# A change to a kernel

A Trainium2 kernel in Tile for eight cores. Each change is traced through the code before it is run; then its result is given, and at the end why.

## The inputs

From the reference program:

~~~python
kernel_name = 'mk_adaln_ffn_d2_seqx_r8_23f270'
~~~

The reference program's inputs, by name, type and shape, before any split over the cores:

~~~text
x: bfloat16 [2, 512, 128]
cond_1024: bfloat16 [2, 128]
mask_Bx1x1xS_ff0: bfloat16 [2, 1, 1, 512]
L0_cond_c_attn_w: bfloat16 [128, 384]
L0_cond_c_attn_b: bfloat16 [384]
L0_cond_c_proj_w: bfloat16 [128, 128]
L0_cond_c_proj_b: bfloat16 [128]
L0_cond_uk_w: bfloat16 [128, 128]
L0_cond_uk_b: bfloat16 [128]
L0_cond_uv_w: bfloat16 [128, 128]
L0_cond_uv_b: bfloat16 [128]
L0_ffn_expert_tokens: bfloat16 [8, 128]
L0_ffn_W1: bfloat16 [8, 128, 512]
L0_ffn_b1: bfloat16 [8, 512]
L0_ffn_W2: bfloat16 [8, 512, 512]
L0_ffn_b2: bfloat16 [8, 512]
L0_ffn_W3: bfloat16 [8, 512, 128]
L0_ffn_b3: bfloat16 [8, 128]
L1_cond_weight: bfloat16 [1, 128, 128, 1]
L1_ffn_gate_w: bfloat16 [128, 8]
L1_ffn_c_fc: bfloat16 [8, 128, 512]
L1_ffn_fc_bias: bfloat16 [8, 1, 512]
L1_ffn_c_proj: bfloat16 [8, 512, 128]
L1_ffn_proj_bias: bfloat16 [8, 1, 128]
~~~

## The kernel

This version passes the check below. Lines that stand in the diff are not repeated here, as marked.

~~~python
import concourse.bass as bass
import concourse.tile as tile
from concourse import mybir
F32 = mybir.dt.float32
BF = mybir.dt.bfloat16
ALU = mybir.AluOpType
AF = mybir.ActivationFunctionType
AX = mybir.AxisListType
NEG = -30000.0
SQ8 = 8.0 ** 0.5
CAP = 320.0
def input_shard_spec():
    return {
        "x": ("core_a", None, None),
        "cond_1024": ("core_a", None),
        "mask_Bx1x1xS_ff0": ("core_a", None, None, None),
        "L0_cond_uk_w": (("core_b", "hbm"), None),
        "L0_cond_uv_w": (("core_b", "hbm"), None),
        "L0_cond_uk_b": (("core_b", "hbm"),),
        "L0_cond_uv_b": (("core_b", "hbm"),),
    }
# ... lines 22 to 28 stand in the diff
    with tc.sbuf_pool(name="c", bufs=1) as cp, tc.sbuf_pool(name="w", bufs=3) as wp, \
            tc.psum_pool(name="ps", bufs=1) as pp:
        def T(shape, dt, name):
            return cp.tile(shape, dt, name=name)
        def S1(shape=(128, 512), dt=F32):
            return pp.tile(list(shape), dt, name="s1", tag="s1", bufs=3)
        def S2(shape=(128, 512), dt=F32):
            return pp.tile(list(shape), dt, name="s2", tag="s2", bufs=2)
        def MM(shape=(128, 512), dt=F32):
            return pp.tile(list(shape), dt, name="mm", tag="mm", bufs=2)
        x_sb = T([128, 4, 128], BF, "x_sb")
# ... lines 40 to 50 stand in the diff
        SP.dma_start(out=ukb, in_=ins["L0_cond_uk_b"][:].unsqueeze(0))
        SP.dma_start(out=uk[:, 1], in_=ins["L0_cond_uv_w"][:, :])
        SP.dma_start(out=uvb, in_=ins["L0_cond_uv_b"][:].unsqueeze(0))
# ... lines 54 to 70 stand in the diff
        POOL.memset(warm[:], 0.0)
        ACT.activation(out=warm[:], in_=warm[:], func=AF.Exp)
        POOL.memset(onesb[:, 0:128], 1.0)
        POOL.affine_select(out=idb[:], in_=onesb[:, 0:128], pattern=[[-1, 128]], compare_op=ALU.is_equal,
                           fill=0.0, base=0, channel_multiplier=1)
# ... lines 76 to 82 stand in the diff
        zer = T([128, 128], BF, "zer")
# ... lines 84 to 94 stand in the diff
        bm = T([128, 4], F32, "bm")
        DVE.memset(bm[:], 0.0)
        for a in range(4):
            DVE.memset(bm[32 * a:32 * a + 32, a:a + 1], 1.0)
        pid = DVE.partition_id()
        jj = pid % 4
        msel = T([128, 4, 4, 32], BF, "msel")
        DVE.memset(msel[:], 0.0)
        Va = T([128, 4, 4, 9], BF, "Va")
        DVE.memset(Va[:], 1.0)
        onef = T([1, 128], F32, "onef")
        DVE.memset(onef[:], 1.0)
        tri = T([128, 128], BF, "tri")
        POOL.affine_select(out=tri[:], in_=zer[:], pattern=[[-1, 128]], compare_op=ALU.is_ge,
                           fill=NEG, base=0, channel_multiplier=1)
        bdv = T([4, 4, 9], BF, "bdv")
        POOL.affine_select(out=bdv[:], in_=onesb[0:4, 0:36].rearrange("p (a d) -> p a d", a=4),
                           pattern=[[-1, 4], [0, 9]], compare_op=ALU.is_equal, fill=0.0, base=0,
# ... lines 113 to 118 stand in the diff
        POOL.dma_start(out=ball[0:8, :], in_=ins["L0_ffn_b1"][:, :])
        POOL.dma_start(out=ball[8:16, :], in_=ins["L0_ffn_b2"][:, :])
        POOL.dma_start(out=ball[16:24, :], in_=ins["L1_ffn_fc_bias"][:, 0, :])
        POOL.dma_start(out=pbr, in_=ins["L0_cond_c_proj_b"][:].unsqueeze(0))
        et = T([8, 128], BF, "et")
        POOL.dma_start(out=et[:], in_=ins["L0_ffn_expert_tokens"][:, :])
        b3 = T([8, 128], BF, "b3")
        POOL.dma_start(out=b3[:], in_=ins["L0_ffn_b3"][:, :])
        w1c = T([128, 128], BF, "w1c")
        POOL.dma_start(out=w1c[:], in_=ins["L1_cond_weight"][0, :, :, 0])
# ... lines 129 to 134 stand in the diff
        fb1 = T([128, 4, 512], BF, "fb1")
        POOL.memset(fb1[:], 0.0)
        POOL.dma_start(out=fb1[0:1], in_=ins["L1_ffn_fc_bias"].rearrange("(e t) o d -> o e t d", t=2)[:, :, 0])
# ... lines 138 to 164 stand in the diff
        def mine(ap):
            return ap.rearrange("p (g a d) -> p g a d", g=4, a=4)[:, bass.ds(jj, 1)].rearrange("p o a d -> p (o a) d")
        keep_warm(4)
        xT = T([128, 512], BF, "xT")
        xt_v = xT.rearrange("p (i k) -> p k i", k=4)
        xa_p, xb_p = S1((128, 2, 128), BF), S2((128, 2, 128), BF)
        for k in range(4):
            PE.transpose((xa_p, xb_p)[k // 2][:, k % 2], x_sb[:, k], idb[:])
        DVE.tensor_copy(out=xt_v[:, 0:2], in_=xa_p[:])
        ACT.copy(out=xt_v[:, 2:4], in_=xb_p[:])
        DVE.tensor_copy(out=wkp[:, :, 1:9], in_=mine(wa[:, 128:256]))
        DVE.tensor_copy(out=ar4[:, 1, :, 1:9], in_=mine(ba[:, 128:256]))
        DVE.tensor_copy(out=ar4[:, 0, :, 1:9], in_=mine(ba[:, 0:128]))
# ... lines 178 to 185 stand in the diff
        bc_p = MM()
        PE.matmul(bc_p[:, 0:1], lhsT=arow[:, 1], rhs=onesb[0:1, 0:1], start=True, stop=True)
        PE.matmul(bc_p[:, 1:2], lhsT=arow[:, 0], rhs=onesb[0:1, 0:1], start=True, stop=True)
        bcol = T([128, 2], F32, "bcol")
# ... lines 190 to 196 stand in the diff
        def kz(a):
            DVE.tensor_scalar(out=KZ[:, a], in0=KT[:], scalar1=bm[:, a:a + 1], scalar2=None, op0=ALU.mult)
        DVE.tensor_scalar(out=KT[:, 0:256], in0=k_p[0][:], scalar1=bcol[:, 0:1], scalar2=None, op0=ALU.add)
        ACT.activation(out=KT[:, 256:512], in_=k_p[1][:], func=AF.Identity, bias=bcol[:, 0:1])
        ACT.activation(out=Q1[:, 384:512], in_=q_p[:, 384:512], func=AF.Identity, bias=bcol[:, 1:2])
        ACT.activation(out=Q1[:, 0:384], in_=q_p[:, 0:384], func=AF.Identity, bias=bcol[:, 1:2])
        kz(0)
        kz(1)
        kz(2)
        m1 = T([128, 4, 4], F32, "m1")
        PT = T([128, 4, 4, 4, 128], BF, "PT")
        PI = T([4, 4, 128], BF, "PI")
        O = T([128, 4, 4, 8], F32, "O")
        OS = T([32, 2, 4, 128], F32, "OS")
        rec = T([128, 4, 4], F32, "rec")
        ic = T([128, 4], BF, "ic")
        kim = T([128, 4], BF, "kim")
        vim = T([4, 4, 9], BF, "vim")
        sim = T([128, 16], F32, "sim")
        UN = {3: [[0], [1], [2], [3]], 2: [[0], [1], [2], [3]], 1: [[0, 1], [2, 3]], 0: [[0, 1, 2, 3]]}
        def qsl(qb):
            return slice(128 * qb, 128 * qb + 128)
        def p1(qb, u):
            w, hs = 128 * (qb + 1), UN[qb][u]
            s_p = S1()
            for i, a in enumerate(hs):
                dg = s_p[:, w * i + w - 128:w * i + w]
                PE.matmul(dg, lhsT=idb[:], rhs=tri[:], start=i == 0, stop=False)
                if qb:
                    PE.matmul(s_p[:, w * i:w * i + w - 128], lhsT=Q1[:, qsl(qb)], rhs=KZ[:, a, 0:w - 128],
                              start=False, stop=False)
                PE.matmul(dg, lhsT=Q1[:, qsl(qb)], rhs=KZ[:, a, qsl(qb)], start=False, stop=i == len(hs) - 1)
            DVE.tensor_reduce(out=m1[:, qb, hs[0]:hs[-1] + 1], in_=s_p[:, 0:w * len(hs)].rearrange("p (h k) -> p h k", k=w),
                              axis=AX.X, op=ALU.max)
        def mx(qb):
            DVE.tensor_tensor(out=msel[:, qb, :, 0:1], in0=m1[:, qb].unsqueeze(2), in1=sim[:, 4 * qb:4 * qb + 4].unsqueeze(2),
                              op=ALU.max)
        q2m, q2s, ops = {}, {}, {}
        def q2(qb):
            mm = q2m[qb] = MM()
            PE.matmul(mm[:, 0:128], lhsT=wqp.rearrange("p a r -> p (a r)"), rhs=xT[:, qsl(qb)], start=True, stop=False)
            PE.matmul(mm[:, 0:128], lhsT=msel[:, qb].rearrange("p a r -> p (a r)"), rhs=idb[:], start=False, stop=True)
            q2s[qb] = wp.tile([128, 128], BF, name="q2")
            if qb > 1:
                ACT.activation(out=q2s[qb][:], in_=mm[:, 0:128], func=AF.Identity, bias=bcol[:, 1:2])
            else:
                DVE.tensor_scalar(out=q2s[qb][:], in0=mm[:, 0:128], scalar1=bcol[:, 1:2], scalar2=None, op0=ALU.add)
        def pi(qb):
            mm = q2m[qb]
            PE.matmul(mm[0:4, 128:256], lhsT=kim[:], rhs=q2s[qb][:], start=True, stop=True)
            ACT.activation(out=PI[:, qb], in_=mm[0:4, 128:256], func=AF.Exp, scale=1.0 / SQ8)
        def p2(qb, u):
            w, hs = 128 * (qb + 1), UN[qb][u]
            s_p = S2()
            for i, a in enumerate(hs):
                for kb in range(qb, -1, -1):
                    dst = s_p[:, w * i + 128 * kb:w * i + 128 * kb + 128]
                    if kb == qb:
                        PE.matmul(dst, lhsT=tri[:], rhs=idb[:], start=i == 0, stop=False)
                    PE.matmul(dst, lhsT=KZ[:, a, qsl(kb)], rhs=q2s[qb][:], start=False,
                              stop=kb == 0 and i == len(hs) - 1)
            ACT.activation(out=PT[:, qb, hs[0]:hs[-1] + 1, 0:qb + 1],
                           in_=s_p[:, 0:w * len(hs)].rearrange("p (h k q) -> p h k q", h=len(hs), q=128),
                           func=AF.Exp, scale=1.0 / SQ8)
        def av(qb):
            mm = ops[qb] = MM()
            PE.matmul(mm[:, 0:36], lhsT=PI[:, qb], rhs=vim.rearrange("p a d -> p (a d)"), start=True, stop=False)
            for a in range(4):
# ... lines 265 to 270 stand in the diff
            DVE.tensor_mul(out=O[:, qb], in0=o3[:, :, 0:8], in1=rec[:, qb].unsqueeze(2).to_broadcast([128, 4, 8]))
        def flip(qb, eng):
            f_p = S1((32, 128))
            PE.transpose(f_p[:], O[:, qb].rearrange("p a d -> p (a d)"), idf[:])
            src = f_p.rearrange("p (i j) -> p j i", j=4).unsqueeze(1).to_broadcast([32, 2, 4, 32])
            if eng is DVE:
                DVE.tensor_copy(out=OS[:, :, :, 32 * qb:32 * qb + 32], in_=src)
            else:
                ACT.copy(out=OS[:, :, :, 32 * qb:32 * qb + 32], in_=src)
        def image_a():
            uT_p = S2((128, 2, 32), BF)
            for t in range(2):
                PE.transpose(uT_p[:, t], uk[:, t], idb[0:32, 0:32])
            ic_p = MM()
            PE.matmul(ic_p[:, 0:4], lhsT=img, rhs=onesb[0:1, 0:4], start=True, stop=True)
            ACT.copy(out=ic[:], in_=ic_p[:, 0:4])
            ACT.copy(out=ukp[:, :, 1:9], in_=uT_p[:, 0].rearrange("p (a d) -> p a d", a=4))
            ACT.copy(out=uvp[:, :, 0:8], in_=uT_p[:, 1].rearrange("p (a d) -> p a d", a=4))
            ACT.copy(out=ar4[:, 2, :, 1:9], in_=ukb.rearrange("p (a d) -> p a d", a=4))
            ACT.copy(out=uvr[:, :, 0:8], in_=uvb.rearrange("p (a d) -> p a d", a=4))
        def image_b():
            mm = MM()
            PE.matmul(mm[:, 4:8], lhsT=ukp.rearrange("p a r -> p (a r)"), rhs=ic[:], start=True, stop=False)
            PE.matmul(mm[:, 4:8], lhsT=arow[:, 2], rhs=onesb[0:1, 0:4], start=False, stop=True)
            PE.matmul(mm[0:4, 8:44], lhsT=ic[:], rhs=uvp.rearrange("p a d -> p (a d)"), start=True, stop=False)
            PE.matmul(mm[0:4, 8:44], lhsT=onesb[0:1, 0:4], rhs=uvr.rearrange("p a d -> p (a d)"), start=False, stop=True)
            DVE.tensor_mul(out=kim[:], in0=mm[:, 4:8], in1=bm[:])
            DVE.tensor_mul(out=vim[:], in0=mm[0:4, 8:44].rearrange("p (a d) -> p a d", a=4), in1=bdv[:])
        def image_c():
            mm = MM()
            for qb in range(4):
                PE.matmul(mm[:, 4 * qb:4 * qb + 4], lhsT=Q1[:, qsl(qb)], rhs=kim[:], start=True, stop=True)
            ACT.copy(out=sim[:], in_=mm[:, 0:16])
        def vproj():
            v_p = S2()
            for k in range(4):
                vv = v_p[:, 32 * k:32 * k + 32]
# ... lines 308 to 332 stand in the diff
        p1(3, 3)
        image_c()
        mx(3)
# ... lines 336 to 440 stand in the diff
            PE.matmul(sc_p[:], lhsT=onef[:], rhs=WE[0:1, 2], start=False, stop=True)
            top = T([128, 8], F32, "top")
            DVE.max(out=top[:], in_=sc_p[:])
            DVE.tensor_scalar(out=w0[:], in0=sc_p[:], scalar1=top[:, 1:2], scalar2=0.5, op0=ALU.is_ge, op1=ALU.mult)
        def gate_c():
            w0T_p = MM((8, 128))
            PE.transpose(w0T_p[:], w0[:], idf[:])
            w0T = T([8, 128], BF, "w0T")
            DVE.tensor_copy(out=w0T[:], in_=w0T_p[:])
            xb_p = MM((128, 128))
            PE.matmul(xb_p[:], lhsT=w0T[:], rhs=b3[:], start=True, stop=False)
            PE.matmul(xb_p[:], lhsT=xTo[:], rhs=idb[:], start=False, stop=True)
            DVE.tensor_copy(out=acc[:], in_=xb_p[:])
        xTo = T([128, 128], BF, "xTo")
        DVE.tensor_copy(out=xTo[:], in_=xt_v[:, bass.ds(jj, 1)].rearrange("p j i -> p (j i)"))
        def hidden(p, brow, name):
            tmp = wp.tile([128, 4, 128], F32, name="tmp")
            DVE.tensor_add(out=tmp[:], in0=p[:], in1=bT[:, brow].unsqueeze(2).to_broadcast([128, 4, 128]))
            h = wp.tile([128, 4, 128], BF, name=name)
# ... lines 460 to 478 stand in the diff
                PE.matmul(y_p[:], lhsT=h2s[e][:, k], rhs=W3[:, e, k], start=k == 0, stop=k == 3)
            if e >= 6:
                DVE.scalar_tensor_tensor(out=acc[:], in0=y_p[:], scalar=w0[:, e:e + 1], in1=acc[:],
                                         op0=ALU.mult, op1=ALU.add)
            else:
                yw = wp.tile([128, 128], F32, name="yw")
                ACT.activation(out=yw[:], in_=y_p[:], func=AF.Identity, scale=w0[:, e:e + 1])
# ... lines 486 to 492 stand in the diff
        mid0(1)
        gate_c()
        down0(0)
        up0(3)
        MAT = T([128, 2, 4, 128], BF, "MAT")
        for e in range(2, 8):
            mid0(e)
# ... lines 500 to 507 stand in the diff
                wmT = T([128, 128], F32, "wmT")
                ACT.copy(out=wmT[:], in_=wmT_p[:])
            if e == 5:
                DVE.tensor_scalar(out=MAT[:, 0], in0=tbl[:, bass.ds(3 - jj, 4)], scalar1=sel[:, 0:1], scalar2=sel[:, 1:2],
                                  op0=ALU.mult, op1=ALU.add)
                DVE.tensor_scalar(out=MAT[:, 1], in0=tbl[:, bass.ds(3 - jj, 4)], scalar1=sel[:, 1:2], scalar2=None,
                                  op0=ALU.mult)
            if e == 7:
                gb = [S1((128, 4, 128)), S1((128, 4, 128))]
                for t in range(2):
                    for c in range(4):
# ... lines 519 to 532 stand in the diff
            if e % 2 == 0:
                if g_p is None:
                    g_p = S1((128, 4, 128))
                    for c in range(4):
                        PE.matmul(g_p[:, c], lhsT=fb1[:, e // 2].rearrange("o (m c) -> o c m", c=4)[:, c],
                                  rhs=e0[:], start=c == 0, stop=False)
                for c in range(4):
                    PE.matmul(g_p[:, c], lhsT=f1v[:, c], rhs=xcb[:], start=False, stop=c == 3)
                gs[e] = wp.tile([128, 4, 128], BF, name="h1")
                ACT.activation(out=gs[e][:], in_=g_p[:], func=AF.Gelu)
            else:
                g_p = S1((128, 4, 128))
# ... lines 545 to 553 stand in the diff
            y1 = y1s[pair][:, 0 if first else 1]
            y1s[e, "y"] = y1
            PE.matmul(y1, lhsT=e0[:], rhs=pb1[:, e], start=True, stop=False)
# ... lines 557 to 562 stand in the diff
        DVE.max(out=tp1[:], in_=lg_p[:])
        M = T([128, 16], BF, "M")
        DVE.tensor_scalar(out=M[:, 0:8], in0=lg_p[:], scalar1=tp1[:, 0:1], scalar2=None, op0=ALU.is_ge)
        DVE.scalar_tensor_tensor(out=M[:, 8:16], in0=lg_p[:], scalar=tp1[:, 1:2], in1=M[:, 0:8],
                                 op0=ALU.is_ge, op1=ALU.subtract)
        G = T([128, 8, 16], BF, "G")
        with tc.collective(replica_groups=[list(range(8))], shared_outs=[G[:]], sems=1) as cc:
# ... lines 570 to 628 stand in the diff
            inc = cc.remote_dma_broadcast_einops(ev[:], fin[:], remote_sem=recv, repeat="R p f -> S p R f")
            cc.wait_inc(recv, inc, acquire=[ev[:]])
        SP.dma_start(out=outs[0].rearrange("b (i j) d -> i b (j d)", j=4),
                     in_=ev.rearrange("p (b j) d -> p b (j d)", b=2))
~~~

## The check

Each version is built for the chip and then run in the instruction-level simulator with its race detector on. The run must end, and the outputs must be finite and agree with the reference within bounds. A version can fail by a data race, a semaphore race, a deadlock, NaN or inf, wrong values, a read of memory that it has not written, or a refusal by the build. The simulator fills memory that was never written with NaN and refuses most reads of bytes that still belong to an earlier tile. Tile gives a tile its slot at its first write; tiles of one tag take their slots in the order in which the code first writes them, while other ready work may be reordered; a deadlock over slots is found when the kernel is built. The race detector takes semaphore waits and drains, with what follows from them, as order. Queue order serves between TensorE's matmuls and transposes, except in the row-tile case below; on another engine it does not order a compute instruction's write after an earlier compute instruction's read, whatever the distance. It also counts as data races, when nothing orders them, two engines on one PSUM bank and 32-partition quadrant, reads included; two matmuls from different row tiles of one tiling mode into one bank and quadrant; and two Pool instructions in which different Q7 cores both read or both write the same 16 partitions, the cores being counted from each operand's start partition. A wait on an engine's compute instruction covers its earlier compute instructions. Most reads of SBUF or PSUM bytes last written under another tensor's name are refused, padding included.

## Change 1, to the kernel above

~~~diff
--- before.py
+++ after.py
@@ -22,7 +22,7 @@
 def kernel(tc, ins, outs):
     nc = tc.nc
     with tc.manual_schedule(engines={mybir.EngineType.PE, mybir.EngineType.Activation, mybir.EngineType.DVE,
-                                    mybir.EngineType.Pool}):
+                                    mybir.EngineType.Pool, mybir.EngineType.SP}):
         _kernel(tc, nc, ins, outs)
 def _kernel(tc, nc, ins, outs):
     PE, ACT, DVE, POOL, SP = nc.tensor, nc.scalar, nc.vector, nc.gpsimd, nc.sync
@@ -40,11 +40,13 @@
         SP.dma_start(out=x_sb[:], in_=ins["x"][0].rearrange("(p k) d -> p k d", k=4))
         wa = T([128, 384], BF, "wa")
         SP.dma_start(out=wa[:], in_=ins["L0_cond_c_attn_w"][:, :])
-        rows = T([1, 1408], BF, "rows")
+        rows = T([1, 896], BF, "rows")
+        mrow = T([128, 512], BF, "mrow")
+        DVE.memset(mrow[:], 0.0)
         ba, img, ukb, uvb = rows[:, 0:384], rows[:, 384:512], rows[:, 512:544], rows[:, 544:576]
-        pbr, mrow = rows[:, 768:896], rows[:, 896:1408]
+        pbr = rows[:, 768:896]
         SP.dma_start(out=ba, in_=ins["L0_cond_c_attn_b"][:].unsqueeze(0))
-        SP.dma_start(out=mrow, in_=ins["mask_Bx1x1xS_ff0"][0, 0])
+        SP.dma_start(out=mrow[0:1], in_=ins["mask_Bx1x1xS_ff0"][0, 0])
         SP.dma_start(out=img, in_=ins["cond_1024"][:, :])
         uk = T([32, 2, 128], BF, "uk")
         SP.dma_start(out=uk[:, 0], in_=ins["L0_cond_uk_w"][:, :])
@@ -54,17 +56,16 @@
         W1 = T([128, 8, 512], BF, "W1")
         W2 = T([128, 8, 4, 512], BF, "W2")
         W3 = T([128, 8, 4, 128], BF, "W3")
-        for e in range(8):
+        def load0(e):
             SP.dma_start(out=W1[:, e], in_=ins["L0_ffn_W1"][e])
             w2 = ins["L0_ffn_W2"][e].rearrange("(p k) n -> p k n", k=4)
             SP.dma_start(out=W2[:, e, 0:2], in_=w2[:, 0:2])
             SP.dma_start(out=W2[:, e, 2:4], in_=w2[:, 2:4])
             SP.dma_start(out=W3[:, e], in_=ins["L0_ffn_W3"][e].rearrange("(p k) n -> p k n", k=4))
+        for e in range(6):
+            load0(e)
         F1 = T([128, 8, 512], BF, "F1")
         F2 = T([128, 8, 4, 128], BF, "F2")
-        for e in range(8):
-            SP.dma_start(out=F1[:, e], in_=ins["L1_ffn_c_fc"][e])
-            SP.dma_start(out=F2[:, e], in_=ins["L1_ffn_c_proj"][e].rearrange("(p k) n -> p k n", k=4))
         onesb = T([128, 512], BF, "onesb")
         idb = T([128, 128], BF, "idb")
         warm = T([1, 8], F32, "warm")
@@ -76,7 +77,8 @@
         DVE.memset(onesb[:, 128:512], 1.0)
         wqp = T([128, 4, 32], BF, "wqp")
         wkp = T([128, 4, 32], BF, "wkp")
-        arow = T([1, 4, 128], BF, "arow")
+        arow = T([1, 3, 128], BF, "arow")
+        am = T([128, 4, 32], BF, "am")
         ukp = T([128, 4, 32], BF, "ukp")
         uvp = T([128, 4, 9], BF, "uvp")
         uvr = T([1, 4, 9], BF, "uvr")
@@ -84,11 +86,12 @@
         DVE.memset(wqp[:], 0.0)
         DVE.memset(wkp[:], 0.0)
         DVE.memset(arow[:], 0.0)
+        DVE.memset(am[:], 0.0)
         DVE.memset(zer[:], 0.0)
         ar4 = arow.rearrange("o t (a r) -> o t a r", a=4)
         DVE.memset(ar4[:, 0, :, 9:10], 1.0)
         DVE.memset(ar4[:, 1:3, :, 0:1], -1.0)
-        DVE.memset(ar4[:, 3, :, 9:10], SQ8)
+        DVE.memset(am[0:1, :, 9:10], SQ8)
         DVE.memset(ukp[:], 0.0)
         DVE.memset(uvp[:], 0.0)
         DVE.memset(uvr[:], 1.0)
@@ -113,6 +116,17 @@
                            channel_multiplier=1)
         idf = T([128, 128], F32, "idf")
         POOL.tensor_copy(out=idf[:], in_=idb[:])
+        cst = T([128, 3, 8], F32, "cst")
+        POOL.memset(cst[:], 0.0)
+        POOL.memset(cst[:, 0, 4:8], 1.0)
+        POOL.memset(cst[:, 1, 0:4], 1.0)
+        POOL.memset(cst[0:64, 2, 4:8], 1.0)
+        POOL.memset(cst[64:128, 2, 0:4], 1.0)
+        perm = T([128, 2, 2, 64], BF, "perm")
+        for u in range(2):
+            for d in range(2):
+                POOL.tensor_copy(out=perm[:, u, d].rearrange("q (g p) -> q g p", g=4),
+                                 in_=idb.rearrange("q (g u p) -> q g u p", g=4, u=2)[:, :, u])
         wpj = T([128, 128], BF, "wpj")
         POOL.dma_start(out=wpj[:], in_=ins["L0_cond_c_proj_w"][:, :])
         ball = T([24, 512], BF, "ball")
@@ -129,6 +143,17 @@
         gw = T([128, 8], BF, "gw")
         POOL.dma_start(out=gw[:], in_=ins["L1_ffn_gate_w"][:, :])
         gwf = T([128, 8], F32, "gwf")
+        wm = T([128, 128], F32, "wm")
+        tbl = T([128, 7, 128], BF, "tbl")
+        ob3 = onesb[:, 0:384].rearrange("p (t i) -> p t i", t=3)
+        POOL.affine_select(out=tbl[:, 0:3], in_=ob3, pattern=[[0, 3], [1, 128]], compare_op=ALU.is_ge,
+                           fill=0.0, base=0, channel_multiplier=-1)
+        POOL.affine_select(out=tbl[:, 3:7], in_=onesb.rearrange("p (t i) -> p t i", t=4), pattern=[[0, 4], [1, 128]],
+                           compare_op=ALU.is_gt, fill=0.0, base=0, channel_multiplier=-1)
+        mh = T([128, 1], F32, "mh")
+        POOL.memset(mh[:], -0.5)
+        POOL.tensor_copy(out=gwf[:], in_=gw[:])
+        POOL.tensor_mul(out=wm[:], in0=wm[:], in1=w1c[:])
         pb1 = T([128, 8, 128], BF, "pb1")
         POOL.memset(pb1[:], 0.0)
         POOL.dma_start(out=pb1[0:1], in_=ins["L1_ffn_proj_bias"].rearrange("e o d -> o e d"))
@@ -138,27 +163,8 @@
         e0 = T([128, 128], BF, "e0")
         POOL.memset(e0[:], 0.0)
         POOL.memset(e0[0:1], 1.0)
-        tbl = T([128, 7, 128], BF, "tbl")
-        ob3 = onesb[:, 0:384].rearrange("p (t i) -> p t i", t=3)
-        POOL.affine_select(out=tbl[:, 0:3], in_=ob3, pattern=[[0, 3], [1, 128]], compare_op=ALU.is_ge,
-                           fill=0.0, base=0, channel_multiplier=-1)
-        POOL.affine_select(out=tbl[:, 3:7], in_=onesb.rearrange("p (t i) -> p t i", t=4), pattern=[[0, 4], [1, 128]],
-                           compare_op=ALU.is_gt, fill=0.0, base=0, channel_multiplier=-1)
-        cst = T([128, 3, 8], F32, "cst")
-        POOL.memset(cst[:], 0.0)
-        POOL.memset(cst[:, 0, 4:8], 1.0)
-        POOL.memset(cst[:, 1, 0:4], 1.0)
-        POOL.memset(cst[0:64, 2, 4:8], 1.0)
-        POOL.memset(cst[64:128, 2, 0:4], 1.0)
-        perm = T([128, 2, 2, 64], BF, "perm")
-        for u in range(2):
-            for d in range(2):
-                POOL.tensor_copy(out=perm[:, u, d].rearrange("q (g p) -> q g p", g=4),
-                                 in_=idb.rearrange("q (g u p) -> q g u p", g=4, u=2)[:, :, u])
-        mh = T([128, 1], F32, "mh")
-        POOL.memset(mh[:], -0.5)
-        POOL.tensor_copy(out=gwf[:], in_=gw[:])
         dum = pp.tile([128, 512], F32, name="dum", tag="dum", bufs=1)
+        sel = T([128, 3], F32, "sel")
         def keep_warm(n, cols=512):
             for _ in range(n):
                 PE.matmul(dum[:, 0:cols], lhsT=onesb[:, 0:128], rhs=onesb[:, 0:cols], start=True, stop=True)
@@ -178,8 +184,8 @@
         DVE.tensor_copy(out=wqp[:, :, 1:9], in_=mine(wa[:, 0:128]))
         k_p = [S1((128, 256)), S2((128, 256))]
         for t in range(2):
-            PE.matmul(k_p[t][:], lhsT=arow[:, 3], rhs=mrow[:, 256 * t:256 * t + 256], start=True, stop=False)
-        keep_warm(1, 256)
+            PE.matmul(k_p[t][:], lhsT=am.rearrange("p a r -> p (a r)"), rhs=mrow[:, 256 * t:256 * t + 256], start=True, stop=False)
+        keep_warm(2, 256)
         for t in range(2):
             PE.matmul(k_p[t][:], lhsT=wkp.rearrange("p a r -> p (a r)"), rhs=xT[:, 256 * t:256 * t + 256],
                       start=False, stop=True)
@@ -190,7 +196,8 @@
         DVE.tensor_copy(out=bcol[:], in_=bc_p[:, 0:2])
         q_p = S1()
         PE.matmul(q_p[:], lhsT=wqp.rearrange("p a r -> p (a r)"), rhs=xT[:], start=True, stop=True)
-        keep_warm(3)
+        keep_warm(5, 256)
+        DVE.tensor_copy(out=sel[:].unsqueeze(2), in_=cst[:, :, bass.ds(7 - pid, 1)])
         Q1 = T([128, 512], BF, "Q1")
         KT = T([128, 512], BF, "KT")
         KZ = T([128, 4, 512], BF, "KZ")
@@ -265,6 +272,21 @@
                 for kb in range(qb + 1):
                     PE.matmul(mm[:, 9 * a:9 * a + 9], lhsT=PT[:, qb, a, kb], rhs=Va[:, kb, a],
                               start=False, stop=kb == qb and a == 3)
+        def av10():
+            mm = MM()
+            for qb in (1, 0):
+                c0 = 36 * qb
+                PE.matmul(mm[:, c0:c0 + 36], lhsT=PI[:, qb], rhs=vim.rearrange("p a d -> p (a d)"),
+                          start=qb == 1, stop=False)
+                for a in range(4):
+                    for kb in range(qb + 1):
+                        PE.matmul(mm[:, c0 + 9 * a:c0 + 9 * a + 9], lhsT=PT[:, qb, a, kb], rhs=Va[:, kb, a],
+                                  start=False, stop=kb == qb and a == 3 and qb == 0)
+            o3 = mm[:, 0:72].rearrange("p (q a d) -> p (q a) d", q=2, a=4)
+            r3 = rec[:, 0:2].rearrange("p q a -> p (q a)").unsqueeze(2)
+            DVE.reciprocal(out=r3, in_=o3[:, :, 8:9])
+            DVE.tensor_mul(out=O[:, 0:2].rearrange("p q a d -> p (q a) d"), in0=o3[:, :, 0:8],
+                           in1=r3.to_broadcast([128, 8, 8]))
         def norm(qb):
             o3 = ops[qb][:, 0:36].rearrange("p (a d) -> p a d", a=4)
             DVE.reciprocal(out=rec[:, qb].unsqueeze(2), in_=o3[:, :, 8:9])
@@ -308,25 +330,57 @@
                 PE.matmul(vv, lhsT=xT[:, qsl(k)], rhs=wv.rearrange("p a d -> p (a d)"), start=True, stop=False)
                 PE.matmul(vv, lhsT=onesb[0:1, 0:128], rhs=bv.rearrange("p a d -> p (a d)"), start=False, stop=True)
             ACT.copy(out=Va[:, :, :, 0:8], in_=v_p[:, 0:128].rearrange("p (k a d) -> p k a d", k=4, d=8))
-        sel = T([128, 3], F32, "sel")
         wpu = T([128, 2, 128], BF, "wpu")
-        wm = T([128, 128], F32, "wm")
-        late = {}
+        bT = T([128, 24, 4], F32, "bT")
+        etT = T([128, 8], F32, "etT")
+        pcol = T([128, 1], F32, "pcol")
+        wT = T([128, 2, 128], F32, "wT")
+        WE = T([128, 3, 8], F32, "WE")
+        sq = T([128, 128], F32, "sq")
+        ssq = T([128, 1], F32, "ssq")
+        dn = T([128, 1], F32, "dn")
         def late_a():
-            late["w"] = S1((128, 2, 128))
+            w_p = S2((128, 2, 128))
             for u in range(2):
-                PE.matmul(late["w"][:, u], lhsT=perm[:, u].rearrange("q d r -> q (d r)"), rhs=wpj[:], start=True, stop=True)
-            DVE.tensor_copy(out=sel[:].unsqueeze(2), in_=cst[:, :, bass.ds(7 - pid, 1)])
-            DVE.tensor_scalar(out=wpu[:], in0=late["w"][:], scalar1=sel[:, 2:3], scalar2=None, op0=ALU.mult)
+                PE.matmul(w_p[:, u], lhsT=perm[:, u].rearrange("q d r -> q (d r)"), rhs=wpj[:], start=True, stop=True)
+            ACT.activation(out=wpu[:], in_=w_p[:], func=AF.Identity, scale=sel[:, 2:3])
         def late_b():
-            ib_p = S1((128, 128))
-            PE.matmul(ib_p[:], lhsT=onesb[0:1, 0:128], rhs=img, start=True, stop=True)
-            DVE.scalar_tensor_tensor(out=wm[:], in0=ib_p[:], scalar=128.0 ** -0.5, in1=w1c[:], op0=ALU.mult, op1=ALU.mult)
+            bT_p = S2((128, 4, 24), BF)
+            for c in range(4):
+                PE.transpose(bT_p[:, c], ball.rearrange("r (p c) -> r c p", c=4)[:, c], idb[0:24, 0:24])
+            ACT.copy(out=bT.rearrange("p r c -> p c r"), in_=bT_p[:])
+        def late_c():
+            ib_p = S2((128, 256))
+            PE.matmul(ib_p[:, 0:128], lhsT=onesb[0:1, 0:128], rhs=img, start=True, stop=True)
+            PE.matmul(ib_p[:, 128:129], lhsT=pbr, rhs=onesb[0:1, 0:1], start=True, stop=True)
+            ACT.activation(out=wm[:], in_=ib_p[:, 0:128], func=AF.Identity, scale=128.0 ** -0.5)
+            ACT.copy(out=pcol[:], in_=ib_p[:, 128:129])
+        def late_d():
+            etT_p = S2((128, 8), BF)
+            PE.transpose(etT_p[:], et[:], idb[0:8, 0:8])
+            ACT.copy(out=etT[:], in_=etT_p[:])
+            wT_p = S2((128, 2, 128), BF)
+            for u in range(2):
+                PE.transpose(wT_p[:, u], wpu[:, u], idb[:])
+            ACT.copy(out=wT[:], in_=wT_p[:])
+        def gate_a():
+            we_p = S2((128, 3, 8))
+            for u in range(2):
+                PE.matmul(we_p[:, u], lhsT=wT[:, u], rhs=etT[:], start=True, stop=True)
+            PE.matmul(we_p[0:1, 2], lhsT=pcol[:], rhs=etT[:], start=True, stop=True)
+            ACT.copy(out=WE[:, 0:2], in_=we_p[:, 0:2])
+            ACT.copy(out=WE[0:1, 2], in_=we_p[0:1, 2])
+        def mix_norm():
+            ACT.activation(out=sq[:], in_=wm[:], func=AF.Square, accum_out=ssq[:])
+            POOL.tensor_scalar(out=ssq[:], in0=ssq[:], scalar1=1e-8, scalar2=None, op0=ALU.add)
+            POOL.tensor_tensor(out=dn[:], in0=ssq[:], in1=mh[:], op=ALU.pow)
+            POOL.tensor_scalar(out=wm[:], in0=wm[:], scalar1=dn[:], scalar2=None, op0=ALU.mult)
         wv = T([128, 4, 8], BF, "wv")
         bv = T([1, 4, 8], BF, "bv")
         p1(3, 0)
+        keep_warm(1, 256)
+        p1(3, 1)
         image_a()
-        p1(3, 1)
         kz(3)
         p1(3, 2)
         image_b()
@@ -336,105 +390,75 @@
         DVE.tensor_copy(out=wv[:], in_=mine(wa[:, 256:384]))
         DVE.tensor_copy(out=bv[:], in_=mine(ba[:, 256:384]))
         p1(2, 0)
+        late_a()
         p1(2, 1)
         q2(3)
+        vproj()
         p1(2, 2)
-        vproj()
-        p1(2, 3)
-        mx(2)
         pi(3)
         p2(3, 0)
         p2(3, 1)
+        p1(2, 3)
+        mx(2)
+        p2(3, 2)
         p1(1, 0)
-        p2(3, 2)
+        q2(2)
+        p2(3, 3)
         p1(1, 1)
         mx(1)
-        q2(2)
-        p2(3, 3)
         pi(2)
+        p2(2, 0)
         p1(0, 0)
         mx(0)
-        p2(2, 0)
+        q2(1)
         p2(2, 1)
-        q2(1)
+        av(3)
         p2(2, 2)
+        norm(3)
+        q2(0)
         pi(1)
-        q2(0)
         p2(2, 3)
-        av(3)
-        norm(3)
+        flip(3, DVE)
         p2(1, 0)
-        flip(3, DVE)
+        p2(1, 1)
         pi(0)
-        p2(1, 1)
-        late_a()
         p2(0, 0)
         av(2)
         norm(2)
-        late_b()
+        av10()
         flip(2, DVE)
-        av(1)
-        norm(1)
-        keep_warm(2)
-        av(0)
-        norm(0)
         flip(1, DVE)
         flip(0, ACT)
-        keep_warm(1)
         OX = T([128, 2, 128], F32, "OX")
         with tc.collective(replica_groups=[list(range(8))], shared_outs=[OX[:]], sems=1) as cc:
             (recv,) = cc.sems
             inc = cc.remote_dma_broadcast_einops(OX[:], OS.rearrange("p b j i -> p (b j) i"), remote_sem=recv,
                                                  rearrange="R (u p) S i -> S (R p) u i", sizes={"u": 2, "p": 16})
             cc.wait_inc(recv, inc, acquire=[OX[:]])
-        def gate_a():
-            we_p = MM((128, 3, 8))
-            for u in range(2):
-                PE.matmul(we_p[:, u], lhsT=wT[:, u], rhs=etT[:], start=True, stop=True)
-            PE.matmul(we_p[0:1, 2], lhsT=pcol[:], rhs=etT[:], start=True, stop=True)
-            WE = T([128, 3, 8], F32, "WE")
-            ACT.copy(out=WE[:, 0:2], in_=we_p[:, 0:2])
-            ACT.copy(out=WE[0:1, 2], in_=we_p[0:1, 2])
-            return WE
         ACT.activation(out=warm[0:1, :], in_=PI[0:1, 0, 0:8], func=AF.Gelu)
-        bT_p = S2((128, 4, 24), BF)
-        for c in range(4):
-            PE.transpose(bT_p[:, c], ball.rearrange("r (p c) -> r c p", c=4)[:, c], idb[0:24, 0:24])
-        bT = T([128, 24, 4], F32, "bT")
-        ACT.copy(out=bT.rearrange("p r c -> p c r"), in_=bT_p[:])
-        ssq = T([128, 1], F32, "ssq")
-        sq = T([128, 128], F32, "sq")
-        ACT.activation(out=sq[:], in_=wm[:], func=AF.Square, accum_out=ssq[:])
-        POOL.tensor_scalar(out=ssq[:], in0=ssq[:], scalar1=1e-8, scalar2=None, op0=ALU.add)
-        dn = T([128, 1], F32, "dn")
-        POOL.tensor_tensor(out=dn[:], in0=ssq[:], in1=mh[:], op=ALU.pow)
-        etT_p = S2((128, 8), BF)
-        PE.transpose(etT_p[:], et[:], idb[0:8, 0:8])
-        etT = T([128, 8], F32, "etT")
-        ACT.copy(out=etT[:], in_=etT_p[:])
-        pc_p = S2((128, 1))
-        PE.matmul(pc_p[:], lhsT=pbr, rhs=onesb[0:1, 0:1], start=True, stop=True)
-        pcol = T([128, 1], F32, "pcol")
-        ACT.copy(out=pcol[:], in_=pc_p[:])
-        wT_p = S1((128, 2, 128), BF)
-        for u in range(2):
-            PE.transpose(wT_p[:, u], wpu[:, u], idb[:])
-        wT = T([128, 2, 128], F32, "wT")
-        ACT.copy(out=wT[:], in_=wT_p[:])
-        keep_warm(1)
-        WE = gate_a()
-        keep_warm(2)
+        late_b()
+        late_c()
+        late_d()
+        gate_a()
+        mix_norm()
+        keep_warm(3)
         aT_p = S1((128, 128))
         PE.matmul(aT_p[:], lhsT=pbr, rhs=onesb[0:1, 0:128], start=True, stop=False)
         OXb = T([128, 2, 128], BF, "OXb")
         DVE.tensor_copy(out=OXb[:], in_=OX[:])
+        DVE.tensor_copy(out=W1[0:1, 6, 0:1], in_=OX[0:1, 0, 0:1])
+        for e in (6, 7):
+            load0(e)
+        for e in range(8):
+            SP.dma_start(out=F1[:, e], in_=ins["L1_ffn_c_fc"][e])
+            SP.dma_start(out=F2[:, e], in_=ins["L1_ffn_c_proj"][e].rearrange("(p k) n -> p k n", k=4))
         for u in range(2):
             PE.matmul(aT_p[:], lhsT=wpu[:, u], rhs=OXb[:, u], start=False, stop=u == 1)
         aTb = T([128, 128], BF, "aTb")
         DVE.tensor_copy(out=aTb[:], in_=aT_p[:])
         acc = T([128, 128], F32, "acc")
         w0 = T([128, 8], F32, "w0")
-        def gate_b(WE):
+        def gate_b():
             sc_p = MM((128, 8))
             for u in range(2):
                 PE.matmul(sc_p[:], lhsT=OX[:, u], rhs=WE[:, u], start=u == 0, stop=False)
@@ -460,19 +484,28 @@
             ACT.activation(out=h[:], in_=tmp[:], func=AF.Gelu)
             return h
         h1s, h2s = {}, {}
+        def halves(tiles, brow, name):
+            h = wp.tile([128, 4, 128], BF, name=name)
+            for t in range(2):
+                c = slice(2 * t, 2 * t + 2)
+                tmp = wp.tile([128, 2, 128], F32, name="tmph")
+                DVE.tensor_add(out=tmp[:], in0=tiles[t][:], in1=bT[:, brow, c].unsqueeze(2).to_broadcast([128, 2, 128]))
+                ACT.activation(out=h[:, c], in_=tmp[:], func=AF.Gelu)
+            return h
         def up0(e):
-            h1_p = S1((128, 4, 128))
+            h1_p = [S1((128, 2, 128)), S1((128, 2, 128))] if e == 0 else S1((128, 4, 128))
             w1v = W1[:, e].rearrange("p (m c) -> p c m", c=4)
             for c in range(4):
-                PE.matmul(h1_p[:, c], lhsT=w1v[:, c], rhs=aTb[:], start=True, stop=True)
-            h1s[e] = hidden(h1_p, e, "h1")
+                PE.matmul(h1_p[c // 2][:, c % 2] if e == 0 else h1_p[:, c], lhsT=w1v[:, c], rhs=aTb[:], start=True, stop=True)
+            h1s[e] = (halves if e == 0 else hidden)(h1_p, e, "h1")
         def mid0(e):
-            h2_p = S2((128, 4, 128))
+            h2_p = [S2((128, 2, 128)), S2((128, 2, 128))] if e == 7 else S2((128, 4, 128))
             w2v = W2[:, e].rearrange("p k (m c) -> p k c m", c=4)
             for c in range(4):
                 for k in range(4):
-                    PE.matmul(h2_p[:, c], lhsT=w2v[:, k, c], rhs=h1s[e][:, k], start=k == 0, stop=k == 3)
-            h2s[e] = hidden(h2_p, 8 + e, "h2")
+                    PE.matmul(h2_p[c // 2][:, c % 2] if e == 7 else h2_p[:, c], lhsT=w2v[:, k, c], rhs=h1s[e][:, k],
+                              start=k == 0, stop=k == 3)
+            h2s[e] = (halves if e == 7 else hidden)(h2_p, 8 + e, "h2")
         def down0(e):
             y_p = MM((128, 128))
             for k in range(4):
@@ -486,7 +519,7 @@
                 POOL.tensor_add(out=acc[:], in0=acc[:], in1=yw[:])
         up0(0)
         up0(1)
-        gate_b(WE)
+        gate_b()
         keep_warm(2)
         mid0(0)
         up0(2)
@@ -500,8 +533,6 @@
             down0(e - 1)
             if e + 2 < 8:
                 up0(e + 2)
-            if e == 2:
-                POOL.tensor_scalar(out=wm[:], in0=wm[:], scalar1=dn[:], scalar2=None, op0=ALU.mult)
             if e == 3:
                 wmT_p = MM((128, 128))
                 PE.transpose(wmT_p[:], wm[:], idf[:])
@@ -519,14 +550,14 @@
                         PE.matmul(gb[t][:, c], lhsT=fb1[:, t].rearrange("o (m c) -> o c m", c=4)[:, c],
                                   rhs=e0[:], start=c == 0, stop=False)
         down0(7)
-        keep_warm(5, 256)
+        keep_warm(3, 256)
         xc_p = MM((128, 128))
         PE.matmul(xc_p[:], lhsT=acc[:], rhs=wmT[:], start=True, stop=True)
         xcb = T([128, 128], BF, "xcb")
         DVE.tensor_copy(out=xcb[:], in_=xc_p[:])
         xcf = T([128, 128], F32, "xcf")
         ACT.copy(out=xcf[:], in_=xc_p[:])
-        keep_warm(3, 256)
+        keep_warm(2, 256)
         gs, y1s = {}, {}
         def up1(e, g_p=None):
             f1v = F1[:, e].rearrange("p (m c) -> p c m", c=4)
@@ -545,9 +576,9 @@
                 for c in range(4):
                     PE.matmul(g_p[:, c], lhsT=f1v[:, c], rhs=xcb[:], start=True, stop=True)
                 gs[e] = hidden(g_p, 16 + e, "h1")
-        def down1(e, pair):
+        def down1(e, pair, bank=None):
             if pair not in y1s:
-                y1s[pair] = S2((128, 2, 128))
+                y1s[pair] = S2((128, 2, 128)) if bank is None else bank[:, 0:256].rearrange("p (t d) -> p t d", t=2)
                 first = True
             else:
                 first = False
@@ -557,6 +588,7 @@
             for k in range(4):
                 PE.matmul(y1, lhsT=gs[e][:, k], rhs=F2[:, e, k], start=False, stop=k == 3)
         up1(0, gb[0])
+        up1(2, gb[1])
         lg_p = MM((128, 8))
         PE.matmul(lg_p[:], lhsT=xcf[:], rhs=gwf[:], start=True, stop=True)
         tp1 = T([128, 8], F32, "tp1")
@@ -570,59 +602,57 @@
             (recv,) = cc.sems
             inc = cc.remote_dma_broadcast_einops(G[:], M[:], remote_sem=recv, repeat="R p f -> S p R f")
             cc.wait_inc(recv, inc, acquire=[G[:]])
-        up1(2, gb[1])
+        dv = T([128, 1], F32, "dv")
+        th = T([128, 1], F32, "th")
+        pr = T([128, 2], F32, "pr")
+        A = T([128, 2, 8], F32, "A")
+        Wt = T([128, 16], F32, "Wt")
+        Wc = T([128, 8], F32, "Wc")
+        fin = T([128, 128], BF, "fin")
+        accb = T([128, 128], F32, "accb")
+        def comb(e, dst=None, first=False):
+            if first:
+                DVE.tensor_scalar(out=accb[:], in0=y1s[e, "y"], scalar1=Wc[:, e:e + 1], scalar2=None, op0=ALU.mult)
+            else:
+                src = accb if dst is accb else acc
+                DVE.scalar_tensor_tensor(out=(dst or acc)[:], in0=y1s[e, "y"], scalar=Wc[:, e:e + 1],
+                                         in1=src[:], op0=ALU.mult, op1=ALU.add)
+        up1(4)
+        DVE.tensor_sub(out=dv[:], in0=tp1[:, 1:2], in1=tp1[:, 0:1])
         up1(1)
-        dv = T([128, 1], F32, "dv")
-        DVE.tensor_sub(out=dv[:], in0=tp1[:, 1:2], in1=tp1[:, 0:1])
-        th = T([128, 1], F32, "th")
+        down1(0, 0)
         ACT.activation(out=th[:], in_=dv[:], func=AF.Tanh, scale=0.5)
-        down1(0, 0)
+        down1(2, 0)
+        up1(6)
         up1(3)
-        down1(2, 0)
-        pr = T([128, 2], F32, "pr")
+        down1(4, 1)
         DVE.tensor_scalar(out=pr[:, 0:1], in0=th[:], scalar1=-0.5, scalar2=0.5, op0=ALU.mult, op1=ALU.add)
         DVE.tensor_scalar(out=pr[:, 1:2], in0=th[:], scalar1=0.5, scalar2=0.5, op0=ALU.mult, op1=ALU.add)
-        A = T([128, 2, 8], F32, "A")
         DVE.tensor_mul(out=A[:], in0=M.rearrange("p (k e) -> p k e", k=2), in1=pr[:].unsqueeze(2).to_broadcast([128, 2, 8]))
-        up1(4)
+        up1(5)
         down1(1, 1)
         r_p = MM((128, 16))
         for r in range(8):
             PE.matmul(r_p[:], lhsT=MAT[:, r // 4, r % 4], rhs=G[:, r], start=r == 0, stop=False)
         for r in range(8):
             PE.matmul(r_p[:, 8:16], lhsT=onesb[:, 0:128], rhs=G[:, r, 0:8], start=False, stop=r == 7)
-        Wt = T([128, 16], F32, "Wt")
         DVE.scalar_tensor_tensor(out=Wt[:], in0=r_p[:], scalar=CAP, in1=A.rearrange("p k e -> p (k e)"),
                                  op0=ALU.is_lt, op1=ALU.mult)
-        Wc = T([128, 8], F32, "Wc")
         DVE.tensor_add(out=Wc[:], in0=Wt[:, 0:8], in1=Wt[:, 8:16])
-        fin = T([128, 128], BF, "fin")
-        accb = T([128, 128], F32, "accb")
-        def comb(e, last=False):
-            DVE.scalar_tensor_tensor(out=fin[:] if last else acc[:], in0=y1s[e, "y"], scalar=Wc[:, e:e + 1],
-                                     in1=acc[:], op0=ALU.mult, op1=ALU.add)
-        def comb_p(e, first=False):
-            yw = accb if first else wp.tile([128, 128], F32, name="yw")
-            ACT.activation(out=yw[:], in_=y1s[e, "y"], func=AF.Identity, scale=Wc[:, e:e + 1])
-            if not first:
-                POOL.tensor_add(out=accb[:], in0=accb[:], in1=yw[:])
-        up1(5)
-        comb_p(0, True)
-        comb_p(2)
-        down1(3, 1)
-        up1(6)
-        comb(1)
         up1(7)
-        comb(3)
-        down1(4, 2)
-        down1(5, 2)
-        down1(6, 3)
-        comb_p(4)
-        comb(5)
+        down1(6, 2, dum)
+        down1(3, 2, dum)
+        comb(0)
+        comb(2, None, True)
+        comb(4)
+        comb(1, accb)
+        down1(5, 3)
+        comb(6)
+        comb(3, accb)
         down1(7, 3)
         DVE.tensor_add(out=acc[:], in0=acc[:], in1=accb[:])
-        comb(6)
-        comb(7, True)
+        comb(5)
+        comb(7, fin)
         ev = T([128, 8, 128], BF, "ev")
         with tc.collective(replica_groups=[list(range(8))], shared_outs=[ev[:]], sems=1) as cc:
             (recv,) = cc.sems
~~~

### Trace

1. Hunks in order.
- SP joins `manual_schedule`, so SP's queue follows code order.
- `rows` shrinks to 896 columns; `mrow` becomes a zeroed [128, 512] tile with its DMA into row 0.
- `load0(e)` runs for 6 experts; F1/F2 loads and experts 6 and 7 move behind OX.
- `arow` loses row 3; `am` [128, 4, 32] replaces it.
- `cst`, `perm` move up the Pool stream.
- `wm`, `tbl`, `mh`, `gwf` copy and a Pool multiply on `wm` are placed after the `gw` DMA.
- `sel` is declared and written earlier; the `keep_warm` counts change.
- `av10` joins query blocks 1 and 0 in one MM tile.
- `late_a` to `late_d`, `gate_a`, `mix_norm` use S2 tiles and hoisted SBUF tiles.
- The attention order changes.
- `halves` splits expert 0 up and expert 7 mid into two tiles.
- Layer 1 order changes; pair 2 uses the `dum` bank; `comb` builds `acc` and `accb` on DVE.

2. Mask row. Writers of `mrow`: `DVE.memset(mrow[:], 0.0)`, then `SP.dma_start(out=mrow[0:1], ...)`. Does the matmul read unwritten rows? All 128 partitions are zeroed first, and `am` is zeroed with `DVE.memset(am[:], 0.0)` before `am[0:1, :, 9:10]` gets SQ8. The product is SQ8 times the mask on row 9 of each head, plus 127 zero rows. That equals the old one-row product.

3. `rows`: the highest slice is `pbr = rows[:, 768:896]`, inside 896. `arow` keeps indices 0, 1, 2, and the printed users are `arow[:, 0]`, `arow[:, 1]`, `arow[:, 2]`. In range.

4. SP queue. Could it block for ever? `DVE.tensor_copy(out=W1[0:1, 6, 0:1], in_=OX[0:1, 0, 0:1])` stands before `load0(6)`, so SP's DMA into W1[:, 6] waits for that DVE write, which waits for the exchange. The exchange needs OS, which needs x, weights of attention and biases; all those SP loads are earlier in code. Experts 0 to 5 are ahead of them too or independent. No cycle shows.

5. The moved `wm` block. The lines in the new text run without a gap from `gw`:
`wm = T([128, 128], F32, "wm")`, the two `affine_select` calls on `tbl`, `POOL.memset(mh[:], -0.5)`, `POOL.tensor_copy(out=gwf[:], in_=gw[:])`, then
`POOL.tensor_mul(out=wm[:], in0=wm[:], in1=w1c[:])`.
Who writes `wm` before that read? `T` calls `cp.tile(...)`, which writes nothing. The selects write `tbl`; the others write `mh` and `gwf`. The old writer, `DVE.scalar_tensor_tensor(out=wm[:], in0=ib_p[:], ...)`, is removed. The new writer is in `late_c`: `ACT.activation(out=wm[:], in_=ib_p[:, 0:128], func=AF.Identity, scale=128.0 ** -0.5)`, which is a function body called after the OX collective.

6. Could the later ACT write be ordered before the Pool multiply? Dependencies are tracked in code order, and Pool is under `manual_schedule`. The multiply is traced at setup, so the ACT write is a write after it, and is made to wait for it. The multiply is thus the first access of `wm` and reads all 128 × 512 bytes per partition row of a tile that has no earlier write. `cp` has `bufs=1` and each name its own slot, so the bytes are not a reused tile's either. The read is of memory never written, on every schedule.

7. What would follow if the run went on? NaN times `w1c` goes into `wm`, then `late_c` overwrites the whole tile with the scaled image row. `mix_norm` squares that and scales by `dn`; no other printed line multiplies by `w1c`. The mix weights would lack `L1_cond_weight`, so the values of layer 1 would be wrong as well. The unwritten read is met earlier.

8. `sel`: written by `DVE.tensor_copy(out=sel[:].unsqueeze(2), in_=cst[:, :, bass.ds(7 - pid, 1)])`, with `cst` filled by Pool before it. For pid 0 the index is 7, for pid 7 it is 0. Inside 8 columns; `late_a` reads it later.

9. MM slots (2). Trip: q2(3), then q2(2); q2(1) needs q2(3) freed by `pi(3)`, already passed. av(3) needs q2(2) freed by `pi(2)`. q2(0) needs av(3) freed by `norm(3)`, one line ahead. av(2) needs q2(1) freed by `pi(1)`. av10 needs q2(0), freed by `pi(0)`. No wait points back on its own queue.

10. `av10` accumulation. `start=qb == 1` only for the first matmul, into columns 36 to 71. Columns 0 to 35 of qb 0 are written with no start. By the Trainium skill's PSUM page a first matmul clears bits over the whole bank, so the first write onto columns 0 to 35 overwrites and the rest add. Columns are disjoint. It holds, and `o3` reads 72 columns, all written.

11. `h1` slots (3) in layer 1: gs0, gs2, gs4, then gs1 needs gs0, read by `down1(0, 0)` after `up1(1)` in code. The waiting queue is ACT; PE runs up1(1)'s matmuls and goes on to down1(0), which needs gs0 alone. The same shape holds for gs3 on `down1(4, 1)`, gs5 on `down1(1, 1)` and gs7 on `down1(6, 2, dum)`. ACT waits, PE moves.

12. S1 (3) there: gb[0], gb[1], g4, then g1 takes gb[0] after gelu 0; g6 after gelu 2; g3 after gelu 4; g5 after the DVE add of 1; g7 after gelu 6, whose slot wait is on down1(2, 0), earlier on PE. Free of cycles.

13. S2 and `dum`: pairs 0 and 1 fill S2; pair 3 needs pair 0 freed by `comb(0)` and `comb(2, None, True)`, both before `down1(5, 3)`. In `dum` the start of expert 3 clears bits, not expert 6's finished data. The last `keep_warm` precedes it on PE, and the DVE reads are ordered by Tile's bank tracking.

14. `comb`: the first write of `accb` is `comb(2, None, True)`, before `comb(1, accb)`. `acc` takes 0, 4, 6, then the sum, then 5, and 7 goes to `fin`. All eight experts appear once.

15. Weighing. The orders, slots and banks traced above close. The Pool multiply at setup does not: its `in0=wm[:]` precedes every write of `wm`, on every core and schedule, and is met far ahead of the lost factor `w1c`. The forecast is a read of never-written memory; NaN on the way is the neighbouring label for the same event, and wrong values the later consequence.

Verdict before the run: it reads memory that it has not written, or goes out of bounds (chance of passing: 2 in 100).

### Result

The version read memory that it had not written, or went out of bounds.

~~~text
concourse.bass_interp.WorkerFailure: Worker process crashed during simulation: 1 (exit code 1), 2 (exit code 1), 3 (exit code 1), 4 (exit code 1), 5 (exit code 1), 6 (exit code 1), 7 (exit code 1), 8 (exit code 1)
Worker 1 raised RuntimeError: Attempt to read data for sbuf tensor wm_225 (id: 43) accessed memory that's uninitialized
(The other workers' errors are in this exception's `raised`, and on stderr.)
~~~

## Why change 1 failed

Another version passed the same check. Against the failing version:

~~~diff
--- before.py
+++ after.py
@@ -153,7 +153,6 @@
         mh = T([128, 1], F32, "mh")
         POOL.memset(mh[:], -0.5)
         POOL.tensor_copy(out=gwf[:], in_=gw[:])
-        POOL.tensor_mul(out=wm[:], in0=wm[:], in1=w1c[:])
         pb1 = T([128, 8, 128], BF, "pb1")
         POOL.memset(pb1[:], 0.0)
         POOL.dma_start(out=pb1[0:1], in_=ins["L1_ffn_proj_bias"].rearrange("e o d -> o e d"))
@@ -371,6 +370,7 @@
             ACT.copy(out=WE[:, 0:2], in_=we_p[:, 0:2])
             ACT.copy(out=WE[0:1, 2], in_=we_p[0:1, 2])
         def mix_norm():
+            POOL.tensor_mul(out=wm[:], in0=wm[:], in1=w1c[:])
             ACT.activation(out=sq[:], in_=wm[:], func=AF.Square, accum_out=ssq[:])
             POOL.tensor_scalar(out=ssq[:], in0=ssq[:], scalar1=1e-8, scalar2=None, op0=ALU.add)
             POOL.tensor_tensor(out=dn[:], in0=ssq[:], in1=mh[:], op=ALU.pow)
~~~

The failing line is `POOL.tensor_mul(out=wm[:], in0=wm[:], in1=w1c[:])` in the setup stream, after `POOL.tensor_copy(out=gwf[:], in_=gw[:])`. `wm = T([128, 128], F32, "wm")` only declares the tile, and the lines between write `tbl`, `mh` and `gwf`. The first writer, `ACT.activation(out=wm[:], in_=ib_p[:, 0:128], func=AF.Identity, scale=128.0 ** -0.5)` in `late_c`, is traced after the OX exchange, so as a later write it comes behind the multiply. The Pool read is therefore the first access, and the simulator stops at `wm_225`.

The deciding rule is the check's: for most reads, this Pool multiply's included, bytes must be written, under that name, before the read. The message confirms it.

Hunk 1 removes the early multiply. Hunk 2 puts it at the head of `mix_norm`, which is called after `late_c`, so it reads the scaled image row. This cures the fault. In the kernel before the change, one `DVE.scalar_tensor_tensor` in `late_b` wrote `wm` from `ib_p` and `w1c` without reading `wm`.

A chip would also give wrong values (inferred, not run): the code has `late_c` overwrite the garbage product, but `w1c` is then missing from `wm` and the layer 1 mixing is wrong.

The trace in hindsight. Step 5 decided it: it listed every instruction between the `T` call and the multiply and found no writer of `wm`. Step 6 rightly placed the `late_c` write after the read.

One false statement is in step 1: "`late_a` to `late_d`, `gate_a`, `mix_norm` use S2 tiles". `mix_norm` uses no PSUM tile; it touches only `wm`, `sq`, `ssq`, `mh` and `dn`. Another is the size in step 6, "128 × 512 bytes per partition row": `wm` is [128, 128] in F32, so the multiply reads 512 bytes in each of 128 partitions. The conclusion rests on neither.

The second fault, in step 7, the lost `L1_cond_weight` factor, was real in the failing code, though no run reached it. The passing version does not have it, since hunk 2 restores the factor. That version's pass also settles, for the check only, the doubts of steps 4 and 8 to 14.

To carry over. When a fused operation is split into a plain write and an in-place multiply, and the parts are moved to different places, check that the write of the tile is traced before the multiply reads it.
